# A change to a kernel

A Trainium2 kernel in raw Bass. Each change is traced through the code before it is run; then its result is given, and at the end why.

## The inputs

From the reference program:

~~~python
kernel_name = 'mk_gnn_ffn_d1_gnn_r8_6b59af'
~~~

The reference program's inputs, by name, type and shape:

~~~text
x: float32 [1250, 512]
src: int32 [20000]
dst: int32 [20000]
L0_gnn_Wq: float32 [512, 2048]
L0_gnn_bq: float32 [2048]
L0_gnn_Wk: float32 [512, 2048]
L0_gnn_bk: float32 [2048]
L0_gnn_Wv: float32 [512, 2048]
L0_gnn_bv: float32 [2048]
L0_gnn_Wskip: float32 [512, 2048]
L0_gnn_bskip: float32 [2048]
L0_gnn_Wlin: float32 [2048, 512]
L0_gnn_blin: float32 [512]
L0_gnn_gamma: float32 [512]
L0_gnn_beta: float32 [512]
L0_ffn_and_w1: float32 [160, 160]
L0_ffn_and_b1: float32 [160]
L0_ffn_and_w2: float32 [160, 160]
L0_ffn_and_b2: float32 [160]
L0_ffn_or_w1: float32 [160, 160]
L0_ffn_or_b1: float32 [160]
L0_ffn_or_w2: float32 [160, 160]
L0_ffn_or_b2: float32 [160]
L0_ffn_xor_w1: float32 [160, 160]
L0_ffn_xor_b1: float32 [160]
L0_ffn_xor_w2: float32 [160, 160]
L0_ffn_xor_b2: float32 [160]
~~~

## The kernel

This version passes the check below. Parts that the changes do not touch are left out, as marked.

~~~python
from contextlib import ExitStack
import numpy as np
import concourse.bass as bass
from concourse import mybir
F32 = mybir.dt.float32
F32R = mybir.dt.float32r
BF16 = mybir.dt.bfloat16
F16 = mybir.dt.float16
I32 = mybir.dt.int32
U16 = mybir.dt.uint16
U8 = mybir.dt.uint8
ALU = mybir.AluOpType
ACT = mybir.ActivationFunctionType
AX_X = mybir.AxisListType.X
N = 1250
E = 20000
D = 512
H = 4
P = 128
R = 128
NT = -(-N // R)
ER = 125
# ... lines 23 to 33 stand in the diff
RING = 13
MARGIN = 2
SCALE = 1.0 / float(np.sqrt(D))
MASKED = 1.0e30
EPS = 1e-5
BANK = 512
HID = 160
FEAT = 6
OPS = 3
ROW_FEAT = 2 * FEAT
FEAT_ROWS = 3 * OPS * ROW_FEAT
Z_LOW = 80
# ... lines 46 to 49 left out
COLS = [(0, 512), (512, 512), (1024, N - 1024)]
PLANES = 6
NP = -(-N // PLANES)
# ... lines 53 to 56 left out
PT_GROUPS = [(0, 4), (4, 4), (8, 2)]
# ... lines 58 to 61 left out
def window(d):
    share = E * R // N
# ... lines 64 to 87 left out
def graph_layer(nc, x, src, dst, weights, bias_cols, blin, gamma, beta, mlp_w1, mlp_w2, mlp_b2, out):
    mats = nc.dram_tensor("products", [2 * H, P, 2, KC, D], F32).ap()
    with ExitStack() as ctx:
        at = [(nc.sbuf_base + 511) // 512 * 512]
        sizes = {F32: 4, F32R: 4, I32: 4, BF16: 2, F16: 2, U16: 2}
        def put(name, shape, dt):
            t = nc.alloc_sbuf_tensor_at(name, shape, dt, offset=at[0])
            at[0] += (int(np.prod(shape[1:])) * sizes[dt] + 31) // 32 * 32
            return t
        def sem(name):
            return ctx.enter_context(nc.semaphore(name))
        xT_at = at[0]
        xT = [put(f"xT_{s}", [P, KC, XW], F32R) for s in ("hi", "lo")]
# ... lines 101 to 105 left out
        ident = put("ident", [P, P], F32)
# ... lines 107 to 142 left out
        node_id = put("node_id", [P, XW], F16)
# ... lines 144 to 161 left out
        again_src = stage[1][:].rearrange("p k n -> p (k n)").bitcast(BF16)[:, 0:N]
        uv_rows = stage[0][0:2 * H, 0:2, :]
        rows = stage[0][0:4, 2, :]
        cd_rows = stage[1][0:2 * H].rearrange("p k n -> p (k n)")[:, 0:XW]
# ... lines 166 to 179 left out
        feat3 = put("feat3", [P, 3, OPS, ROW_FEAT], F32R)
        featT = put("featT", [FEAT_ROWS, R], F32R)
        feat_hi = put("feat_hi", [P, 2, FEAT], F32R)
        feat_lo = put("feat_lo", [P, 2, FEAT], F32R)
        z_low = [put(f"z_low{i}", [P, Z_LOW], F32) for i in range(2)]
        junk = put("junk", [P, D], BF16)
        assert at[0] <= first_at + 2 * 2 * PLANES * NP, at[0] - first_at
        at[0] = arena
        tail_at = at[0]
        mbuf = put("mbuf", [P, 2, KC, D], F32R)
        gbuf = put("gbuf", [P, 2, KC, D], F32R)
        tT = put("tT", [P, 2, KC, T_SLOTS, P], F32R)
# ... lines 192 to 198 stand in the diff
        beta_bc = put("beta_bc", [P, D], F32)
        w2_bc = put("w2_bc", [P, OPS * HID], F32)
        w1_parts = put("w1_parts", [FEAT_ROWS, 2, OPS * HID], F32R)
        b2_bc = put("b2_bc", [P, OPS], F32)
        xres_at = at[0]
        xres = [put(f"xres{i}", [P, D], F32) for i in range(2)]
        centred = put("centred", [P, D], F32)
        tail_end = at[0]
        at[0] = xres_at
        w1_raw = put("w1_raw", [FEAT_ROWS, 2, OPS * HID], F32)
        assert at[0] <= xres_at + 2 * 4 * D
        at[0] = tail_end
        assert at[0] <= arena + 2 * KC * D * 4, at[0] - arena
        ps_s = ctx.enter_context(nc.psum_tensor("ps_s", [P, 3 * BANK], F32))
        ps_t = ctx.enter_context(nc.psum_tensor("ps_t", [P, 2, BANK], F32))
        ps_o = ctx.enter_context(nc.psum_tensor("ps_o", [P, BANK], F32))
        ps_r = ctx.enter_context(nc.psum_tensor("ps_r", [P, 2, BANK], F32))
        wbank = [ps_t[:, 0, :], ps_t[:, 1, :], ps_o[:, :], ps_r[:, 0, :]]
        ps_brow = ps_r[0:4, 1, :]
        ps_uv = ps_s[0:2 * H, BANK:3 * BANK].rearrange("p (a n) -> p a n", a=2)
        ps_uvT = [ps_s[:, BANK * (1 + a):BANK * (1 + a) + KC * 2 * H] for a in range(2)]
        ps_bcast = [ps_s[0:R, 2 * BANK:3 * BANK], ps_r[0:R, 1, :]]
        ps_cd = ps_s[0:R, 0:NT * 2 * H].rearrange("p (t s h) -> p t h s", s=2, h=H)
        ps_cc = ps_s[0:R, NT * 2 * H:NT * 2 * H + H]
        ps_total = ps_s[0:1, BANK:BANK + NT * SUMS]
# ... lines 224 to 249 left out
        xt_done, xt_hi, xt_free = sem("xt_done"), sem("xt_hi"), sem("xt_free")
        bias_parts, uv_done, uv_saved, uvT_done = (sem("bias_parts"), sem("uv_done"), sem("uv_saved"),
                                                   sem("uvT_done"))
        pads_ready = sem("pads_ready")
        g0_ready, g0_taken = sem("g0_ready"), sem("g0_taken")
        cd_rows_done, cd_rows_saved, cd_done, cd_ready = (sem("cd_rows_done"), sem("cd_rows_saved"),
                                                          sem("cd_done"), sem("cd_ready"))
        brow_done, brow_saved, bcast_done, bcast_saved = (sem("brow_done"), sem("brow_saved"),
                                                          sem("bcast_done"), sem("bcast_saved"))
        skip_done, skip_free = sem("skip_done"), sem("skip_free")
        rot_done, rot_hi, rot_free = sem("rot_done"), sem("rot_hi"), sem("rot_free")
        scores_done, mask_ready, top_ready = sem("scores_done"), sem("mask_ready"), sem("top_ready")
# ... lines 262 to 267 stand in the diff
        z_mean, z_square, z_rstd, z_scale = sem("z_mean"), sem("z_square"), sem("z_rstd"), sem("z_scale")
        rows_marked, w1_ready = sem("rows_marked"), sem("w1_ready")
        z_low_ready, choice_ready, gate_ready = sem("z_low_ready"), sem("choice_ready"), sem("gate_ready")
        feat_ready, featT_done, featT_ready = sem("feat_ready"), sem("featT_done"), sem("featT_ready")
        o_scaled, o_ready = sem("o_scaled"), sem("o_ready")
        block = ctx.enter_context(nc.Block())
        def ps_feat(t):
            return ps_t[0:FEAT_ROWS, (t + 1) % 2, 2 * R:3 * R]
        def x_tile(t):
            return x_aside[0:R, t, :] if t < X_ASIDE else acc[0:R, t, :]
        def raw(n):
            return early[n - 2] if n in (2, 3) else stage[n % 2]
# ... lines 280 to 286 stand in the diff
        for last in (False, True):
            for t in range(NT - 2):
                fill[last, "y", t] = t
            c = NT - 2
            saved = NT - 2
            for k in range(NT + 6):
                if last and 0 <= k - 5 < NT:
                    fill[last, "hid", k - 5] = c
                    c += 2
                for job in t_jobs.get(k, []) + ([] if last else next_jobs.get(k, [])):
                    fill[last, "t", job] = c
# ... lines 298 to 304 left out
                    saved += 1
        LAST_Y = fill[False, "y", NT - 1]
        LAST_T = fill[False, "t", t_jobs[7][-1]]
        def side_fills(last, k):
            jobs = t_jobs.get(k, []) + ([] if last else next_jobs.get(k, []))
            return [(fill[last, "t", job], *job) for job in jobs]
        def t_part(g, part):
            a, w = T_GROUPS[g]
            return ([part], w) if w == 4 else ([2 * part, 2 * part + 1], w)
        def t_slice(s, c, g):
            a, w = T_GROUPS[g]
# ... lines 316 to 321 stand in the diff
            return g0[:, bass.ds(h, 1), c]
        def cd_col(h, d):
            return cd[0:R, d, bass.ds(h, 1)]
        def rot(h, local):
            return 4 + 20 * h + local
        @block.sync
        def _(sp):
            for k in range(KC):
                for n in range(2):
                    sp.dma_start(stage[n][:, k, :], weights[n][0][:, k, :]).then_inc(first_in[n][k], 16)
            sp.dma_start(bcol[:], bias_cols).then_inc(bias_in, 16)
            for n in (3, 2):
                sp.dma_start(early[n - 2][:], weights[n][0]).then_inc(early_in[n - 2], 16)
            for i, ends in enumerate((src, dst)):
# ... lines 336 to 342 left out
            sp.dma_start(acc[0:LAST_ROWS, NT - 1, :], x[full:N, :]).then_inc(x_in, 16)
# ... lines 344 to 367 left out
            def load_x(t):
                rows = min(R, N - R * t)
                sp.dma_start(xres[t % 2][0:rows, :], x[R * t:R * t + rows, :]).then_inc(xres_in[t % 2], 16)
            def store(t):
                rows = min(R, N - R * t)
# ... lines 373 to 385 left out
        def _(pool):
            nc.gpsimd.iota(node_id[0:ER, :], [[1, XW]], base=0, channel_multiplier=0,
                           allow_small_or_imprecise_dtypes=True).then_inc(ids_ready, 1)
            nc.gpsimd.memset(ones[:], 1.0).then_inc(pool_step, 1)
            nc.gpsimd.memset(ident[:], 0.0).then_inc(pool_step, 1)
# ... lines 391 to 395 left out
            nc.gpsimd.affine_select(out=ident[:], in_=ident[:], compare_op=ALU.not_equal, fill=1.0, base=0,
# ... lines 397 to 410 left out
            def link(ins):
                steps[0] += 1
                ins.then_inc(pool_step, 1)
                pool.wait_ge(pool_step, steps[0])
            def factors(t, ready):
                link(nc.gpsimd.tensor_scalar(veps[0:R, t], mv[0:R, t, 1], EPS, None, ALU.add))
                link(nc.gpsimd.tensor_tensor(rstd[0:R, t], veps[0:R, t], eps_pow[0:R, t], ALU.pow))
                link(nc.gpsimd.tensor_tensor(nmr[0:R, t], mv[0:R, t, 0], rstd[0:R, t], ALU.mult))
# ... lines 419 to 427 left out
            link(nc.gpsimd.memset(row_mask[:, 0:1], 1.0))
            for base, way in ((-OPS * ROW_FEAT, 1), (2 * OPS * ROW_FEAT - 1, -1)):
                link(nc.gpsimd.affine_select(out=row_mask[:, 0:1], in_=row_mask[:, 0:1], compare_op=ALU.is_ge,
# ... lines 431 to 433 left out
            def inverse_spread(t, square, ready):
                link(nc.gpsimd.tensor_scalar(veps[0:R, t:t + 1], stats[0:R, t, square:square + 1], 1.0 / D, EPS,
# ... lines 436 to 448 left out
            def choice(t):
                z, w = z_low[t % 2], s_w[t % 2]
                pool.wait_ge(z_low_ready, t + 1)
                link(nc.gpsimd.tensor_scalar(s_flag, z[0:R, 1:4], 0.5, None, ALU.is_gt))
                nc.gpsimd.tensor_copy(w[:, 0:1], s_flag[:, 0:1])
                link(nc.gpsimd.tensor_scalar(s_act, s_flag[:, 0:1], -1.0, 1.0, ALU.mult, ALU.add))
                link(nc.gpsimd.tensor_tensor(w[:, 1:2], s_act, s_flag[:, 1:2], ALU.mult))
                link(nc.gpsimd.tensor_tensor(w[:, 2:3], s_act, w[:, 1:2], ALU.subtract))
                nc.gpsimd.tensor_tensor(s_act, w[:, 2:3], s_flag[:, 2:3], ALU.mult).then_inc(choice_ready, 1)
            def gates(t):
                z, w, gate, b2 = z_low[t % 2], s_w[t % 2], s_gate[t % 2], s_b2[t % 2]
                pool.wait_ge(choice_ready, t + 1)
                link(nc.gpsimd.tensor_tensor(s_act, s_act, w[:, 2:3], ALU.subtract))
                nc.gpsimd.tensor_tensor(s_part, w, b2_bc[0:R, :], ALU.mult)
                nc.gpsimd.tensor_scalar(gate, z[0:R, 0:1], 0.5, 2.0, ALU.is_ge, ALU.mult)
                link(nc.gpsimd.tensor_scalar(s_act, s_act, 1.0, None, ALU.add))
                nc.gpsimd.tensor_tensor(gate, s_act, gate, ALU.mult)
                link(nc.gpsimd.tensor_tensor(b2, s_part[:, 0:1], s_part[:, 1:2], ALU.add))
# ... lines 467 to 480 left out
        def _(act):
            def split_hi(p, odd):
                for n in operands(p):
                    if n % 2 == odd:
# ... lines 485 to 492 left out
                        nc.scalar.activation(opnd[n % 4][0][:], raw(n)[:], ACT.Copy).then_inc(hi_ready[odd], 1)
            def pack_counts(d):
# ... lines 495 to 498 left out
                nc.scalar.activation(packed[0:R, :], ps_s[0:R, 0:NP], ACT.Copy).then_inc(packed_ready, 1)
            def save_counts(d):
                act.wait_ge(nibbles_ready, d + 1)
                planes = count[0:R, d, :].rearrange("p (b two n) -> p two b n", two=2, n=NP)
                for half in range(2):
                    digits = nibble[half][0:R, :].bitcast(U8).rearrange("p (n b) -> p b n", b=4)
                    nc.scalar.activation(planes[:, half], digits[:, 0:PLANES // 2, :], ACT.Copy,
                                         accum_out=planesum[0:R, d, half:half + 1]).then_inc(count_saved, 1)
                top_byte = packed[0:R, :].bitcast(U8).rearrange("p (n b) -> p b n", b=4)[:, 3, :]
                nc.scalar.activation(spill[0:R, :], top_byte, ACT.Copy,
                                     accum_out=planesum[0:R, d, 2:3]).then_inc(count_saved, 1)
            def save_product_hi(p, i):
                h, kind = divmod(p, 3)
                if kind == K_PROD:
                    if h == 0:
                        act.wait_ge(prod_done, 4 * p + i + 1)
                        act.wait_ge(prod_free, 4 * p + i)
                        nc.scalar.activation(acc[:, i, :], wbank[bank_of("P", p, i)], ACT.Copy).then_inc(prod_free, 1)
                    if h == H - 1:
                        act.wait_ge(prod_free, 4 * p + i + 1)
                        act.wait_ge(prod_out[i], 32 * H)
                        nc.scalar.activation(prod[0][:, i, :], acc[:, i, :], ACT.Copy).then_inc(prod_hi, 1)
# ... lines 521 to 524 left out
                nc.scalar.activation(prod[0][:, i, :], wbank[bank_of("P", p, i)],
                                     ACT.Copy).then_inc(prod_hi, 1)
            def turned_hi(t):
                act.wait_ge(xt_done, t + 1)
                nc.scalar.activation(xT[0][:, :, R * t:R * t + R],
                                     wbank[bank_of("T", t)].rearrange("p (k r) -> p k r", k=KC),
                                     ACT.Copy).then_inc(xt_hi, 1)
            def norm_x(t):
                if t == 0:
                    act.wait_ge(ln_rstd, 1)
                nc.scalar.activation(x_tile(t), x_tile(t), ACT.Identity, scale=rstd[0:R, t:t + 1],
                                     bias=nmr[0:R, t:t + 1]).then_inc(xn_ready, 1)
            for k in range(KC):
                for n in range(2):
                    act.wait_ge(first_in[n][k], 16)
                    nc.scalar.activation(opnd[n][0][:, k, :], stage[n][:, k, :], ACT.Copy).then_inc(first_hi, 1)
# ... lines 541 to 558 left out
                        norm_x(t)
            def mask(d):
                nc.scalar.activation(maskb[0:R, :], count[0:R, d, 0:N], ACT.Relu, scale=-MASKED,
                                     bias=big[0:R, 0:1]).then_inc(mask_ready, 1)
            def rotating_hi(h, local, kind, a):
                r = rot(h, local)
                act.wait_ge(rot_done, r + 1)
                if kind == "y":
                    nc.scalar.activation(y[:, 0, a, :], ps_r[:, local % 2, :], ACT.Copy).then_inc(rot_hi, 1)
                    return
                parts, w = t_part(*a)
                for j, c in enumerate(parts):
# ... lines 571 to 584 stand in the diff
                act.wait_ge(h_mean, t + 1)
                nc.scalar.activation(junk[0:R, :], acc[0:R, t, :], ACT.Square, scale=-1.0, bias=mv[0:R, t, 0:1],
                                     accum_out=stats[0:R, t, 1:2]).then_inc(h_square, 1)
            def z_squares(t):
                act.wait_ge(res_ready, t + 1)
                nc.scalar.activation(mv[0:R, t, 1:2], stats[0:R, t, 2:3], ACT.Copy, scale=1.0 / D).then_inc(z_mean, 1)
                act.wait_ge(z_mean, t + 1)
                nc.scalar.activation(junk[0:R, :], acc[0:R, t, :], ACT.Square, scale=-1.0, bias=mv[0:R, t, 1:2],
                                     accum_out=stats[0:R, t, 3:4]).then_inc(z_square, 1)
            def scale_rows(t):
                act.wait_ge(z_scale, t + 1)
                act.wait_ge(z_low_ready, t + 1)
                nc.scalar.activation(acc[0:R, t, :], acc[0:R, t, :], ACT.Identity, scale=stats[0:R, t, 4:5],
                                     bias=nmr[0:R, t:t + 1]).then_inc(o_scaled, 1)
            def feat_copy(t):
                act.wait_ge(featT_done, t + 1)
                nc.scalar.activation(featT[:], ps_feat(t), ACT.Copy).then_inc(featT_ready, 1)
            def take_g0(h):
                nc.scalar.activation(g0_now[:], g0_row(h), ACT.Copy).then_inc(g0_taken, 1)
                act.wait_ge(g0_taken, h + 1)
            act.wait_ge(g0_ready, 1)
            take_g0(0)
            for c in range(KC):
                rotating_hi(0, c - KC, "t", (0, c))
            act.wait_ge(count_final, 1)
            mask(0)
            def head(h, last):
                for t in range(NT - 2):
                    rotating_hi(h, t, "y", t)
                for d in range(NT + 5 if last else NT + 2):
                    n = NT * h + d
                    if last and 0 <= d - 4 < NT:
# ... lines 617 to 629 stand in the diff
                            mask((d + 1) % NT)
                    if not last and d == NT:
                        take_g0(h + 1)
                    for local, g, half in side_fills(last, d):
                        rotating_hi(h, local, "t", (g, half))
                    if d < 2:
# ... lines 636 to 643 stand in the diff
        @block.vector
        def _(dve):
            steps = [0]
            def link(ins):
                steps[0] += 1
                ins.then_inc(dve_step, 1)
                dve.wait_ge(dve_step, steps[0])
            def split_lo(p, odd):
                for n in operands(p):
                    if n % 2 == odd:
                        dve.wait_ge(hi_ready[odd], n // 2)
                        nc.vector.tensor_tensor(opnd[n % 4][1][:], raw(n)[:], opnd[n % 4][0][:].bitcast(F32),
                                                ALU.subtract).then_inc(split_ready[odd], 1)
# ... lines 657 to 676 left out
            def skip_lo(i):
                dve.wait_ge(prod_hi, 8 * H + i + 1)
                nc.vector.tensor_tensor(prod[1][:, i, :], acc[:, i, :], prod[0][:, i, :].bitcast(F32),
                                        ALU.subtract).then_inc(ksplit_ready, 1)
            def save_product(p, some):
                h, kind = divmod(p, 3)
                for i in some:
# ... lines 684 to 688 left out
                        nc.vector.tensor_tensor(a, wbank[bank_of("P", p, i)], a, ALU.add).then_inc(prod_free, 1)
                        continue
                    dve.wait_ge(prod_hi, 4 * (2 * h + kind) + i + 1)
                    ins = nc.vector.tensor_tensor(prod[1][:, i, :], wbank[bank_of("P", p, i)], prod[0][:, i, :].bitcast(F32),
                                                  ALU.subtract)
                    ins.then_inc(prod_free, 1)
            def edge_places():
                dve.wait_ge(edges_in, 32 * len(EDGE_ROWS))
                dve.wait_ge(ids_ready, 1)
                link(nc.vector.tensor_copy(edge_f[0:ER], edge_i[0:ER]))
                source, place = edge_f[0:ER, 0, :], at_plane[0:ER, :]
                link(nc.vector.tensor_scalar(place, source, -float(NP // 2), 1.0 / NP, ALU.add, ALU.mult))
                link(nc.vector.tensor_scalar(place, place, ROUND, None, ALU.add))
                link(nc.vector.tensor_scalar(place, place, ROUND, None, ALU.subtract))
                nc.vector.scalar_tensor_tensor(out=edge_p[0:ER, 0, :], in0=place, scalar=-float(NP), in1=source,
                                               op0=ALU.mult, op1=ALU.add)
                link(nc.vector.tensor_scalar(weight_i[0:ER, :], place, 4 * 2.0 ** 23, ONE_BITS, ALU.mult, ALU.add))
# ... lines 706 to 715 left out
            def turned_lo(t):
                dve.wait_ge(xt_hi, t + 1)
                nc.vector.tensor_tensor(xT[1][:, :, R * t:R * t + R],
                                        wbank[bank_of("T", t)].rearrange("p (k r) -> p k r", k=KC),
                                        xT[0][:, :, R * t:R * t + R].bitcast(F32),
                                        ALU.subtract).then_inc(xt_free, 1)
# ... lines 722 to 726 left out
            for k in range(KC):
                for n in range(2):
                    dve.wait_ge(first_hi, 2 * k + n + 1)
                    nc.vector.tensor_tensor(opnd[n][1][:, k, :], stage[n][:, k, :], opnd[n][0][:, k, :].bitcast(F32),
                                            ALU.subtract).then_inc(first_lo, 1)
            dve.wait_ge(early_in[1], 16)
            dve.wait_ge(consts_ready, 1)
            for k in range(KC):
                diagonal = early[1][:, k, P * k:P * k + P]
                ins = nc.vector.tensor_tensor(diagonal, diagonal, ident[:], ALU.add)
# ... lines 737 to 739 left out
            for b in range(4):
# ... lines 741 to 747 left out
                link(nc.vector.tensor_copy(hi, both))
                link(nc.vector.tensor_tensor(lo, both, hi.bitcast(F32), ALU.subtract))
            link(nc.vector.tensor_tensor(bprod[:], bcol[:, 0, :], bcol[:, 1, :], ALU.mult))
# ... lines 751 to 753 left out
            for job in JOBS:
# ... lines 755 to 762 left out
                if p == LAST_G + 2 and i == 0:
                    dve.wait_ge(uvT_done, 1)
                    link(nc.vector.tensor_reduce(g0[:].rearrange("p h k -> p k h"), ps_uvT[1].rearrange(
                        "p (k h s) -> p k h s", k=KC, s=2), AX_X, ALU.add))
                    link(nc.vector.tensor_reduce(u_full[:], ps_uvT[0].rearrange("p (k h s) -> p k h s", k=KC, s=2),
                                                 AX_X, ALU.add))
                    link(nc.vector.tensor_copy(u_parts[:, :, 0, :], u_full[:]))
                    nc.vector.tensor_tensor(u_parts[:, :, 1, :], u_full[:], u_parts[:, :, 0, :].bitcast(F32),
                                            ALU.subtract).then_inc(g0_ready, 1)
# ... lines 772 to 787 left out
                if p == 3 * H - 1:
# ... lines 789 to 791 left out
                    if i == 2:
                        dve.wait_ge(cd_rows_done, 1)
                        dve.wait_ge(split_ready[1], 5 * H // 2 - 1)
                        nc.vector.tensor_copy(cd_rows, ps_s[0:2 * H, 0:XW]).then_inc(cd_rows_saved, 1)
# ... lines 796 to 802 left out
            link(nc.vector.tensor_reduce(cd[0:R], ps_cd, AX_X, ALU.add))
# ... lines 804 to 806 left out
            link(nc.vector.tensor_reduce(bytesum[:], ps_total.rearrange("p (t b) -> p b t", b=SUMS), AX_X,
                                         ALU.add))
            nc.vector.tensor_scalar(bytesum[:, SUMS - 1:], bytesum[:, SUMS - 1:], 1.0e6, None,
                                    ALU.mult).then_inc(pt_free, 1)
            dve.wait_ge(pt_free, 1)
            link(nc.vector.tensor_reduce(total[:], bytesum[:], AX_X, ALU.add))
            link(nc.vector.tensor_scalar(total[:], total[:], float(E), None, ALU.not_equal))
# ... lines 814 to 819 left out
            link(nc.vector.tensor_reduce(rowsum[0:R, :], planesum[0:R, :, 0:SUMS - 1], AX_X, ALU.add))
            dve.wait_ge(total_ready, 1)
            missed = dve.value_load(total_i[0:1, 0:1], min_val=0, max_val=1)
            with dve.If(missed > 0):
                for d in range(NT):
                    def rows_again(t):
                        nc.vector.tensor_scalar(again_src[0:ER, :], node_id[0:ER, 0:N],
# ... lines 827 to 835 left out
                    nc.vector.tensor_reduce(rowsum[0:R, d:d + 1], ps_s[0:R, 0:N], AX_X, ALU.add)
                    nc.vector.tensor_copy(count[0:R, d, 0:N], ps_s[0:R, 0:N]).then_inc(again_saved, 1)
# ... lines 838 to 849 left out
            def rotating_lo(h, local, kind, a, last=False):
                dve.wait_ge(rot_hi, rot(h, highs.get((last, local), local)) + 1)
                if kind == "y":
                    nc.vector.tensor_tensor(y[:, 1, a, :], ps_r[:, local % 2, :],
                                            y[:, 0, a, :].bitcast(F32), ALU.subtract).then_inc(rot_free, 1)
                    return
                g, part_, head = a
                parts, w = t_part(g, part_)
                for j, c in enumerate(parts):
                    ins = nc.vector.scalar_tensor_tensor(
                        out=t_slice(1, c, g), in0=t_bank(local, g, j),
# ... lines 861 to 878 stand in the diff
                                               in1=acc[0:R, d, :], op0=ALU.mult, op1=ALU.add,
                                               **total_out).then_inc(acc_ready, 1)
            tails = [0]
            def chain(ins):
                tails[0] += 1
                ins.then_inc(tail_step, 1)
                dve.wait_ge(tail_step, tails[0])
            def split_w1():
                dve.wait_ge(tail_in, 5 * 16)
                dve.wait_ge(rows_marked, 1)
                nc.vector.memset(feat_lo[0:R].bitcast(F32), 0.0)
# ... lines 890 to 892 left out
                chain(nc.vector.tensor_tensor(w1_raw[:], w1_raw[:], w1_parts[:].bitcast(F32), ALU.subtract))
# ... lines 894 to 898 left out
            def centre(t):
                dve.wait_ge(h_mean, t + 1)
                chain(nc.vector.scalar_tensor_tensor(out=centred[0:R, :], in0=acc[0:R, t, :], scalar=mv[0:R, t, 0:1],
                                                     in1=gamma_bc[0:R, :], op0=ALU.subtract, op1=ALU.mult))
# ... lines 903 to 908 left out
            def features(t):
                z = z_low[t % 2]
                dve.wait_ge(z_rstd, t + 1)
                nc.vector.tensor_scalar(z[0:R, :], acc[0:R, t, 0:Z_LOW], mv[0:R, t, 1:2], rstd[0:R, t:t + 1],
                                        ALU.subtract, ALU.mult).then_inc(z_low_ready, 1)
# ... lines 914 to 920 left out
                nc.vector.tensor_tensor(feat_lo[0:R, :, 2:5], flags, feat_hi[0:R, :, 2:5].bitcast(F32), ALU.subtract)
# ... lines 922 to 936 left out
            def results(t):
                local = fill[True, "hid", t]
                for r in range(2):
                    dve.wait_ge(rot_done, rot(H - 1, local + r) + 1)
                    hid = ps_r[0:R, (local + r) % 2, 0:OPS * HID]
                    nc.vector.scalar_tensor_tensor(out=hid, in0=hid, scalar=0.0, in1=w2_bc[0:R, :], op0=ALU.max,
                                                   op1=ALU.mult, accum_out=s_sel[:, r:r + 1]).then_inc(rot_free, 1)
                dve.wait_ge(rot_free, rot(H - 1, local + 1) + 1)
                dve.wait_ge(gate_ready, t + 1)
                chain(nc.vector.tensor_scalar(s_sel, s_sel, s_b2[t % 2], 0.0, ALU.add, ALU.max))
                chain(nc.vector.tensor_scalar(s_sel, s_sel, 15.0, ROUND, ALU.min, ALU.add))
                for r in range(2):
                    ins = nc.vector.tensor_scalar(hot[:, 16 * r:16 * r + 16], nib_id[0:R, :], s_sel[:, r:r + 1],
                                                  s_gate[t % 2], ALU.is_equal, ALU.mult)
                chain(ins)
                dve.wait_ge(o_scaled, t + 1)
                o = acc[0:R, t, LO_HI_OUT:LO_HI_OUT + 32]
# ... lines 954 to 966 stand in the diff
                        features(d - 4)
                    if d < NT:
# ... lines 969 to 975 stand in the diff
                        nc.vector.tensor_tensor(shift[0:R, d:d + 1], top[0:R, d:d + 1], cd_col(h, d),
                                                ALU.add).then_inc(shift_ready, 1)
                        dve.wait_ge(shift_ready, n + 1)
                        nc.vector.tensor_scalar(nbias[0:R, d:d + 1], cd_col(h, d), shift[0:R, d:d + 1],
# ... lines 980 to 990 stand in the diff
                        nc.vector.tensor_scalar(zcl[0:R, d:d + 1], zsum[0:R, d:d + 1], 1.0e-30, None,
# ... lines 992 to 1005 stand in the diff
                head(h, False)
            head(H - 1, True)
        @block.tensor
        def _(pe):
            def mm3(out_, a, b, start, stop):
                nc.tensor.matmul(out_, a[0], b[0], start=start, stop=False)
                nc.tensor.matmul(out_, a[0], b[1], start=False, stop=False)
                return nc.tensor.matmul(out_, a[1], b[0], start=False, stop=stop)
            def bank_free(*job):
                before = JOBS.index(job) - KC
                if before >= 0 and JOBS[before][0] == "T":
# ... lines 1017 to 1049 left out
            def turn_x(t):
                bank_free("T", t)
                pe.wait_ge(xn_ready, t + 1)
                for k in range(KC):
                    ins = nc.tensor.transpose(wbank[bank_of("T", t)][:, R * k:R * k + R],
                                              x_tile(t)[:, P * k:P * k + P], ident[0:R, 0:R])
                ins.then_inc(xt_done, 1)
            def uv_parts(h, wq, wk):
                if h == 0:
                    pe.wait_ge(bias_parts, 1)
                for a, (w, b) in enumerate(((wq, 1), (wk, 0))):
# ... lines 1061 to 1076 left out
            def cd_by_rows():
# ... lines 1078 to 1080 left out
                for c, w in COLS[0:2] + [(COLS[2][0], XW - COLS[2][0])]:
                    for k in range(KC):
                        for s in range(2):
                            ins = nc.tensor.matmul(ps_s[0:2 * H, c:c + w],
# ... lines 1085 to 1088 left out
            def count_part(d, i):
                if d and i == 0:
                    pe.wait_ge(packed_ready, d)
                for t in quarter(window(d), i):
                    pe.wait_ge(onehot_ready, t + 1)
                    a = R * windows_of(t).index(d)
                    nc.tensor.matmul(ps_s[0:R, 0:NP], onehot_dst[t % RING][0:ER, a:a + R],
# ... lines 1096 to 1099 left out
            for job in JOBS[KC:]:
                if job[0] == "T":
                    turn_x(job[1])
                    continue
                _, p, i = job
                block(p, i)
                if p == LAST_G + 1 and i == KC - 1:
                    pe.wait_ge(uv_saved, 1)
                    for a in range(2):
                        for k in range(KC):
                            ins = nc.tensor.transpose(ps_uvT[a][:, 2 * H * k:2 * H * k + 2 * H],
                                                      uv_rows[:, a, P * k:P * k + P], ident[0:2 * H, 0:2 * H])
# ... lines 1112 to 1119 stand in the diff
                             stop=True).then_inc(total_done, 1)
            pe.wait_ge(brow_saved, 1)
            nc.tensor.matmul(ps_bcast[0], sel[:, 0, :], rows, start=True, stop=True)
            nc.tensor.matmul(ps_bcast[1], sel[:, 1, :], rows, start=True, stop=True).then_inc(bcast_done, 1)
            def skip_tile(t):
                if t >= 2:
                    pe.wait_ge(skip_free, t - 1)
                o = ps_o[0:R, :] if t % 2 == 0 else ps_r[0:R, 0, :]
                for k in range(KC):
                    ins = mm3(o, [xT[s][:, k, R * t:R * t + R] for s in range(2)],
                              [prod[s][:, k, :] for s in range(2)], k == 0, k == KC - 1)
                ins.then_inc(skip_done, 1)
# ... lines 1132 to 1137 left out
            with pe.If(missed > 0):
                pe.wait_ge(bcast_saved, 2)
                for d in range(NT):
                    if d:
                        pe.wait_ge(again_saved, d)
                    def step(t, start, stop):
                        pe.wait_ge(again_ready, ET * d + t + 1)
                        for c, w in COLS:
                            ins = nc.tensor.matmul(ps_s[0:R, c:c + w], onehot_dst[0][0:ER, 0:R],
# ... lines 1147 to 1154 left out
            def score_side(h, local, g, part_, first=False):
                r = rot(h, local)
# ... lines 1157 to 1160 left out
                for j, c in enumerate(parts):
                    for k in range(KC):
                        ins = mm3(t_bank(local, g, j),
# ... lines 1164 to 1166 left out
            def values(h, local, t):
                pe.wait_ge(rot_free, rot(h, local) - 1)
                for k in range(KC):
                    ins = mm3(ps_r[:, local % 2, :], [xT[s][:, k, P * t:P * t + P] for s in range(2)],
                              [mbuf[:, s, k, :] for s in range(2)], k == 0, k == KC - 1)
                ins.then_inc(rot_done, 1)
            def scores(h, d, cols, last):
                n = NT * h + d
                if cols[0] == 0:
                    pe.wait_ge(top_ready, n + 1)
                    if d == 0:
                        pe.wait_ge(rot_free, rot(h, 0))
                    if d in (4, 8):
                        pe.wait_ge(rot_free, rot(h, fill[last, "t", t_jobs[d - 1][-1]] + 1))
                for c, w in [COLS[i] for i in cols]:
                    for k in range(KC):
                        ins = mm3(ps_s[:, c:c + w], [tT[:, s, k, T_SLOT[d], :] for s in range(2)],
                                  [xT[s][:, k, c:c + w] for s in range(2)], k == 0, k == KC - 1)
                if cols[-1] == len(COLS) - 1:
                    ins.then_inc(scores_done, 1)
            def transposes(h, d, groups):
                n = NT * h + d
# ... lines 1189 to 1202 stand in the diff
            def hidden(t):
                pe.wait_ge(w1_ready, 1)
                pe.wait_ge(featT_ready, t + 1)
                for r in range(2):
                    local = fill[True, "hid", t] + r
# ... lines 1208 to 1227 stand in the diff
            for c in range(KC):
                score_side(0, c - KC, 0, c, first=c < 2)
            pe.wait_ge(bcast_saved, 2)
            pe.wait_ge(cd_ready, 1)
            pe.wait_ge(count_final, 1)
            def head(h, last):
                pe.wait_ge(m_in, 16 * (h + 1))
                for t in range(NT - 2):
                    values(h, t, t)
                for d in range(NT + 5 if last else NT + 2):
                    if d < NT:
                        scores(h, d, [0], last)
# ... lines 1240 to 1246 stand in the diff
                    if d < NT:
                        scores(h, d, [1, 2], last)
                    if last and 0 <= d - 5 < NT and not NT <= d < NT + 2:
                        hidden(d - 5)
                    if d != NT + 1:
                        for local, g, half in side_fills(last, d):
                            if g == 0:
                                pe.wait_ge(g_in, 16 * (h + 2))
                            score_side(h, local, g, half)
# ... lines 1256 to 1263 stand in the diff
            head(H - 1, True)
_INS = ["x", "src", "dst", "Wq", "Wk", "Wv", "Wlin", "Wskip", "biases", "blin", "gamma", "beta", "mlp_w1",
        "mlp_w2", "mlp_b2"]
def kernel(**inputs):
    import concourse.bacc as _bacc
    from concourse.bass_utils import run_bass_kernel_spmd as _run
    def g(name):
        return np.ascontiguousarray(inputs[name])
    def rows_first(w):
        return np.ascontiguousarray(w.reshape(H, KC, P, D).transpose(0, 2, 1, 3))
    ops = ("and", "or", "xor")
    w1 = [g(f"L0_ffn_{o}_w1") for o in ops]
# ... lines 1276 to 1301 left out
    out = nc.dram_tensor("out_0", (N, D), F32, kind="ExternalOutput").ap()
# ... lines 1303 to 1306 left out
~~~

## The check

Each version is built for the chip and then run in the instruction-level simulator with its race detector on. The run must end, and the outputs must be finite and agree with the reference within bounds. A version can fail by a data race, a semaphore race, a deadlock, NaN or inf, wrong values, a read of memory that it has not written, or a refusal by the build. The simulator fills memory that was never written with NaN and refuses most reads of bytes that still belong to an earlier tile.

## Change 1, to the kernel above

~~~diff
--- before.py
+++ after.py
@@ -23,11 +23,15 @@
 ET = E // ER
 KC = D // P
 T_GROUPS = [(0, 4), (4, 4), (8, 2)]
-T_SLOT = [2, 3, 4, 5, 0, 1, 2, 3, 4, 5]
-T_SLOTS = 6
+T_SLOT = [1, 2, 3, 4, 0, 1, 2, 3, 0, 1]
+T_SLOTS = 5
 T_COLS = [(0, 512), (512, 512), (1024, N - 1024)]
 NS = -(-N // P)
 XW = NS * P
+Q = 4
+QR = P // Q
+HALVES = [(0, NS // 2), (NS // 2, NS)]
+PE_TURNED = 2 * NT * (H - 1)
 LAST_ROWS = N - (NS - 1) * P
 SPARE = 2 * ER
 RESULTS = 3
@@ -192,7 +196,8 @@
         pT = put("pT", [P, 2, NS, P], F32R)
         y = put("y", [P, 2, NS, D], F32R)
         maskb = put("maskb", [P, N], BF16)
-        prob = [put(f"prob{i}", [P, N], F32) for i in range(2)]
+        prob = [put(f"prob{i}", [P, XW], F32) for i in range(2)]
+        whole = put("whole", [P, NS, P], F32)
         assert at[0] <= nc.sbuf_usable_end, at[0] - nc.sbuf_usable_end
         at[0] = arena
         gamma_bc = put("gamma_bc", [P, D], F32)
@@ -262,6 +267,7 @@
         shift_ready, nbias_ready, exp_done = sem("shift_ready"), sem("nbias_ready"), sem("exp_done")
         prob_ready, zcl_ready, zinv_ready = sem("prob_ready"), sem("zcl_ready"), sem("zinv_ready")
         pt_done, pt_hi, pt_free = sem("pt_done"), sem("pt_hi"), sem("pt_free")
+        turned = sem("turned")
         out_ps, acc_ready = sem("out_ps"), sem("acc_ready")
         h_mean, h_square, h_rstd = sem("h_mean"), sem("h_square"), sem("h_rstd")
         xb_ready, res_ready = sem("xb_ready"), sem("res_ready")
@@ -280,7 +286,7 @@
         def last_use(n):
             h, m = divmod(n, 5)
             return 3 * h + (0, 0, 1, 2, 2)[m]
-        t_jobs = {1: [(1, 0), (1, 1)], 3: [(1, 2), (1, 3)], 5: [(2, 0)], 7: [(2, 1)]}
+        t_jobs = {2: [(1, 0), (1, 1)], 3: [(1, 2), (1, 3)], 5: [(2, 0)], 7: [(2, 1)]}
         next_jobs = {NT: [(0, 0), (0, 1)], NT + 1: [(0, 2), (0, 3)]}
         fill = {}
         highs = {}
@@ -316,6 +322,8 @@
             return tT[:, s, c, T_SLOT[a]:T_SLOT[a] + w, :].rearrange("p t r -> p (t r)")[:, 0:T_COLS[g][1]]
         def t_bank(local, g, j):
             return ps_r[:, local % 2, T_GROUPS[g][1] * P * j:T_GROUPS[g][1] * P * j + T_COLS[g][1]]
+        def at_prob(last, d):
+            return prob[d % 2][0:R, 0:N]
         def g0_row(h):
             return g0[:, bass.ds(h, 1), :].rearrange("p h k -> p (h k)")
         def g0_col(h, c):
@@ -571,14 +579,19 @@
                     ins = nc.scalar.activation(t_slice(0, c, a[0]), t_bank(local, a[0], j), ACT.Identity,
                                                bias=g0_now[:, c:c + 1])
                 ins.then_inc(rot_hi, 1)
-            def pt_high(h, d, groups):
+            def pt_high(d, groups):
                 for j in groups:
                     a, w = PT_GROUPS[j]
-                    m = 3 * (NT * h + d) + j
-                    act.wait_ge(pt_done, m + 1)
+                    act.wait_ge(pt_done, 3 * d + j + 1)
                     nc.scalar.activation(pT[:, 0, a:a + w, 0:R],
                                          ps_t[:, (3 * d + j) % 2, 0:w * R].rearrange("p (k r) -> p k r", k=w),
                                          ACT.Copy).then_inc(pt_hi, 1)
+            def whole_high(h, d):
+                act.wait_ge(turned, NT * h + d + 1)
+                for g, (a, b) in enumerate(HALVES):
+                    act.wait_ge(out_ps, 2 * (NT * h + d) + g + 1)
+                    nc.scalar.activation(pT[:, 0, a:b, :],
+                                         whole[:, a:b, :], ACT.Copy).then_inc(pt_hi, 1)
             def h_squares(t):
                 act.wait_ge(acc_ready, NT * H + t + 1)
                 nc.scalar.activation(mv[0:R, t, 0:1], stats[0:R, t, 0:1], ACT.Copy, scale=1.0 / D).then_inc(h_mean, 1)
@@ -617,13 +630,13 @@
                         z_squares(d - 4)
                     if last and 0 <= d - 5 < NT:
                         feat_copy(d - 5)
-                    if 0 <= d - 2 < NT:
-                        pt_high(h, d - 2, [2])
+                    if last and 0 <= d - 2 < NT:
+                        pt_high(d - 2, [2])
                     if last and 0 <= d - 3 < NT:
                         h_squares(d - 3)
                     if d < NT:
                         act.wait_ge(nbias_ready, n + 1)
-                        nc.scalar.activation(prob[d % 2][0:R, :], prob[d % 2][0:R, :], ACT.Exp, scale=SCALE,
+                        nc.scalar.activation(at_prob(last, d), at_prob(last, d), ACT.Exp, scale=SCALE,
                                              bias=nbias[0:R, d:d + 1]).then_inc(exp_done, 1)
                         if not (last and d == NT - 1):
                             act.wait_ge(top_ready, n + 2)
@@ -636,8 +649,10 @@
                         rotating_hi(h, fill[last, "y", NT - 2 + d], "y", NT - 2 + d)
                     if last and 0 <= d - 4 < NT:
                         scale_rows(d - 4)
-                    if 0 <= d - 1 < NT:
-                        pt_high(h, d - 1, [0, 1])
+                    if last and 0 <= d - 1 < NT:
+                        pt_high(d - 1, [0, 1])
+                    if not last and 0 <= d - 1 < NT:
+                        whole_high(h, d - 1)
             with act.Fori(0, H - 1) as h:
                 head(h, False)
             head(H - 1, True)
@@ -861,18 +876,32 @@
                         scalar=g0_col(head, c), in1=t_slice(0, c, g).bitcast(F32),
                         op0=ALU.add, op1=ALU.subtract)
                 ins.then_inc(rot_free, 1)
-            def pt_low(h, d, groups):
+            def pt_low(d, groups):
                 for j in groups:
                     a, w = PT_GROUPS[j]
-                    m = 3 * (NT * h + d) + j
-                    dve.wait_ge(pt_hi, m + 1)
+                    dve.wait_ge(pt_hi, PE_TURNED + 3 * d + j + 1)
                     nc.vector.tensor_tensor(pT[:, 1, a:a + w, 0:R],
                                             ps_t[:, (3 * d + j) % 2, 0:w * R].rearrange("p (k r) -> p k r", k=w),
                                             pT[:, 0, a:a + w, 0:R].bitcast(F32),
                                             ALU.subtract).then_inc(pt_free, 1)
+            def turn(h, d, half):
+                blocks = prob[d % 2][:].rearrange("p (k r b) -> p r k b", r=Q, b=QR)
+                for r in (2 * half, 2 * half + 1):
+                    for q in range(Q):
+                        ins = nc.vector.transpose(whole[QR * r:QR * r + QR, :, QR * q:QR * q + QR],
+                                                  blocks[QR * q:QR * q + QR, r])
+                if half:
+                    ins.then_inc(turned, 1)
+            def whole_low(h, d):
+                for g, (a, b) in enumerate(HALVES):
+                    dve.wait_ge(pt_hi, 2 * (NT * h + d) + g + 1)
+                    nc.vector.tensor_tensor(pT[:, 1, a:b, :],
+                                            whole[:, a:b, :],
+                                            pT[:, 0, a:b, :].bitcast(F32),
+                                            ALU.subtract).then_inc(pt_free, 1)
             def add_out(h, d, last):
                 n = NT * h + d
-                dve.wait_ge(out_ps, n + 1)
+                dve.wait_ge(out_ps, len(HALVES) * (n + 2))
                 dve.wait_ge(zinv_ready, n + 1)
                 total_out = {"accum_out": stats[0:R, d, 0:1]} if last else {}
                 nc.vector.scalar_tensor_tensor(out=acc[0:R, d, :], in0=ps_o[0:R, :], scalar=zinv[0:R, d:d + 1],
@@ -954,13 +983,15 @@
                 nc.vector.tensor_tensor(o, o, hot, ALU.add).then_inc(o_ready, 1)
             for c in range(KC):
                 rotating_lo(0, c - KC, "t", (0, c, 0))
+            for i in range(2):
+                link(nc.vector.memset(prob[i][:, N:XW], 0.0))
             def head(h, last):
                 for t in range(NT - 2):
                     rotating_lo(h, t, "y", t, last)
                 for d in range(NT + 5 if last else NT + 2):
                     n = NT * h + d
-                    if 0 <= d - 2 < NT:
-                        pt_low(h, d - 2, [2])
+                    if last and 0 <= d - 2 < NT:
+                        pt_low(d - 2, [2])
                     if last and 0 <= d - 3 < NT:
                         centre(d - 3)
                     if last and 0 <= d - 4 < NT:
@@ -969,7 +1000,7 @@
                         dve.wait_ge(scores_done, n + 1)
                         dve.wait_ge(mask_ready, n + 1)
                         nc.vector.memset(total[:], 0.0)
-                        nc.vector.tensor_tensor_reduce(prob[d % 2][0:R, :], ps_s[0:R, 0:N], maskb[0:R, :], 1.0,
+                        nc.vector.tensor_tensor_reduce(at_prob(last, d), ps_s[0:R, 0:N], maskb[0:R, :], 1.0,
                                                        -0.1 * MASKED, ALU.subtract, ALU.max,
                                                        top[0:R, d:d + 1]).then_inc(top_ready, 1)
                         dve.wait_ge(top_ready, n + 2)
@@ -980,11 +1011,11 @@
                                                 SCALE, ALU.subtract, ALU.mult).then_inc(nbias_ready, 1)
                     if last and 0 <= d - 5 < NT:
                         results(d - 5)
-                    for local, g, half in side_fills(last, d):
-                        rotating_lo(h, local, "t", (g, half, h if g else h + 1), last)
+                    if not last and 0 <= d - 1 < NT:
+                        turn(h, d - 1, 1)
                     if d < NT:
                         dve.wait_ge(exp_done, n + 1)
-                        nc.vector.tensor_tensor_reduce(prob[d % 2][0:R, :], prob[d % 2][0:R, :],
+                        nc.vector.tensor_tensor_reduce(at_prob(last, d), at_prob(last, d),
                                                        count[0:R, d, 0:N], 1.0, 0.0, ALU.mult, ALU.add,
                                                        zsum[0:R, d:d + 1]).then_inc(prob_ready, 1)
                         dve.wait_ge(prob_ready, n + 1)
@@ -992,14 +1023,20 @@
                                                 ALU.max).then_inc(zcl_ready, 1)
                         dve.wait_ge(zcl_ready, n + 1)
                         nc.vector.reciprocal(zinv[0:R, d:d + 1], zcl[0:R, d:d + 1]).then_inc(zinv_ready, 1)
+                    for local, g, half in side_fills(last, d):
+                        rotating_lo(h, local, "t", (g, half, h if g else h + 1), last)
                     if d < 2:
                         rotating_lo(h, fill[last, "y", NT - 2 + d], "y", NT - 2 + d, last)
                     if last and 0 <= d - 3 < NT:
                         residual(d - 3)
                     if 2 <= d < NT + 2:
                         add_out(h, d - 2, last)
-                    if 0 <= d - 1 < NT:
-                        pt_low(h, d - 1, [0, 1])
+                    if last and 0 <= d - 1 < NT:
+                        pt_low(d - 1, [0, 1])
+                    if not last and 0 <= d - 1 < NT:
+                        whole_low(h, d - 1)
+                    if not last and d < NT:
+                        turn(h, d, 0)
                     if last and d == 2:
                         split_w1()
             with dve.Fori(0, H - 1) as h:
@@ -1112,8 +1149,10 @@
                     ins.then_inc(uvT_done, 1)
             pe.wait_ge(cd_rows_saved, 1)
             for t in range(NT):
-                nc.tensor.transpose(ps_s[0:R, 2 * H * t:2 * H * t + 2 * H], cd_rows[:, R * t:R * t + R],
-                                    ident[0:2 * H, 0:2 * H])
+                ins = nc.tensor.transpose(ps_s[0:R, 2 * H * t:2 * H * t + 2 * H], cd_rows[:, R * t:R * t + R],
+                                          ident[0:2 * H, 0:2 * H])
+                if t < len(HALVES):
+                    ins.then_inc(out_ps, 1)
             nc.tensor.matmul(ps_cc, ones[:, 0:R], bsum[:], start=True, stop=True).then_inc(cd_done, 1)
             pe.wait_ge(count_saved, SUMS * NT)
             nc.tensor.matmul(ps_total, ones[0:R, 0:1], planesum[0:R].rearrange("p t b -> p (t b)"), start=True,
@@ -1189,14 +1228,14 @@
                 pe.wait_ge(prob_ready, n + 1)
                 for j in groups:
                     a, w = PT_GROUPS[j]
-                    pe.wait_ge(pt_free, 3 * n + (2 if j == 2 else 1))
+                    pe.wait_ge(pt_free, PE_TURNED + 3 * d + (2 if j == 2 else 1))
                     for k in range(w):
                         rows = P if a + k < NS - 1 else LAST_ROWS
                         ins = nc.tensor.transpose(ps_t[0:rows, (3 * d + j) % 2, R * k:R * k + R],
                                                   prob[d % 2][0:R, P * (a + k):P * (a + k) + rows], ident[0:R, 0:R])
                     ins.then_inc(pt_done, 1)
             def turn_features(t):
-                pe.wait_ge(pt_free, min(3 * (NT * (H - 1) + t + 3) + 2, 3 * NT * H + 1))
+                pe.wait_ge(pt_free, PE_TURNED + min(3 * (t + 3) + 2, 3 * NT + 1))
                 pe.wait_ge(feat_ready, t + 1)
                 nc.tensor.transpose(ps_feat(t), feat3[0:R].rearrange("p s o f -> p (s o f)").bitcast(F32),
                                     ident[0:R, 0:R]).then_inc(featT_done, 1)
@@ -1208,20 +1247,23 @@
                     pe.wait_ge(rot_free, rot(H - 1, local) - 1)
                     nc.tensor.matmul(ps_r[0:R, local % 2, 0:OPS * HID], featT[:], w1_parts[:, r, :],
                                      start=True, stop=True).then_inc(rot_done, 1)
-            def outputs(h, d, hid=None):
+            def outputs(h, d, last, hid=None):
                 n = NT * h + d
-                pe.wait_ge(pt_free, 3 * n + 3)
+                pe.wait_ge(pt_free, PE_TURNED + 3 * d + 3 if last else 2 * n + 2)
                 pe.wait_ge(acc_ready, NT + n)
                 if d == 0:
                     pe.wait_ge(rot_free, rot(h, LAST_Y + 1))
                 for t in range(NS):
-                    if t == PT_GROUPS[2][0]:
-                        pe.wait_ge(pt_free, 3 * n + 4)
+                    if last and t == PT_GROUPS[2][0]:
+                        pe.wait_ge(pt_free, PE_TURNED + 3 * d + 4)
+                    if not last and t == HALVES[1][0]:
+                        pe.wait_ge(pt_free, 2 * n + 3)
                     if t == 3 and hid is not None:
                         hidden(hid)
                     ins = mm3(ps_o[:, :], [pT[:, s, t, :] for s in range(2)],
                               [y[:, s, t, :] for s in range(2)], t == 0, t == NS - 1)
-                ins.then_inc(out_ps, 1)
+                    if t in (HALVES[0][1] - 1, NS - 1):
+                        ins.then_inc(out_ps, 1)
             pe.wait_ge(g_in, 16)
             pe.wait_ge(skip_free, NT)
             pe.wait_ge(brow_saved, 1)
@@ -1240,7 +1282,7 @@
                     if not last and d == NT + 1:
                         for local, g, part_ in side_fills(last, d):
                             score_side(h, local, g, part_)
-                    if 0 <= d - 2 < NT:
+                    if last and 0 <= d - 2 < NT:
                         transposes(h, d - 2, [2])
                     if last and 0 <= d - 5 < NT:
                         turn_features(d - 5)
@@ -1256,8 +1298,8 @@
                     if d < 2:
                         values(h, fill[last, "y", NT - 2 + d], NT - 2 + d)
                     if 2 <= d < NT + 2:
-                        outputs(h, d - 2, d - 5 if last and d >= NT else None)
-                    if 0 <= d - 1 < NT:
+                        outputs(h, d - 2, last, d - 5 if last and d >= NT else None)
+                    if last and 0 <= d - 1 < NT:
                         transposes(h, d - 1, [0, 1])
             with pe.Fori(0, H - 1) as h:
                 head(h, False)
~~~

### Trace

1. Hunks in order.
 - Constants: `T_SLOT`/`T_SLOTS` go from 6 to 5 slots. New `Q=4`, `QR=32`, `HALVES=[(0,5),(5,10)]`, `PE_TURNED=2*10*3=60`.
 - SBUF: `prob` widens to XW=1280, `whole` is added, `tT` shrinks.
 - Semaphore `turned` is added.
 - `t_jobs` moves its first pair from step 1 to step 2.
 - `at_prob` returns columns 0:N.
 - ACT: `pt_high` only in the last head, `whole_high` in the others.
 - DVE: `pt_low` last head only; `turn` and `whole_low` otherwise; `add_out` waits a new count; pad memset added; side fills moved after the exp block.
 - PE: two early `out_ps` increments; `transposes` last head only; `outputs` waits and increments by halves.

2. Space. `tT` loses 2·4·128·4 = 4096 bytes. `prob` goes from 5024 to 5120 twice, +192. `whole` is 10·128·4 = 5120. The net is +1216 bytes per partition against `assert at[0] <= nc.sbuf_usable_end`. The allocations before `arena` are left out, so the total cannot be formed. This stays an unmeasured risk.

3. Slots of `tT`. Group 0 (d=0..3) has slots 1..4, group 1 (d=4..7) slots 0..3, group 2 (d=8,9) slots 0,1. Does group 1 overwrite a slot still needed? It fills at steps 2 and 3, overwriting d=0,1,2. PE issues `scores(h, 2, ...)` before step 2's `score_side`, MATMULs complete in program order by the Trainium skill's TensorE page, and ACT writes only after `rot_done`. d=3 reads slot 4, untouched. With the old step 1, d=2's slot would have been lost, so the move is needed. Group 2 at steps 5 and 7 overwrites d=4 and d=5, both scored by step 5. The next head's group 0 at step 10 follows d=9 (slot 1). `scores` at d=4 and 8 waits on `t_jobs[3]` and `t_jobs[7]`, keys that still exist.

4. Rotation order. y 0..7, then y8 at step 0 (local 8), y9 at step 1 (local 9), group 1 locals 10..13, group 2 14 and 15, next head 16..19 when not last. Total 20, matching `4 + 20 * h`. In `outputs`, d=0 waits `rot(h, LAST_Y + 1)`, the count after local 9 is freed. PE, ACT and DVE all take side fills before y within a step, and none coincide now. The `highs` lines are left out; the table is built by the same loop over `t_jobs`.

5. DVE side fills moved after `exp_done`: can this cycle? ACT issues `Exp` before `rotating_hi` in each step. PE at step 3 needs locals 10 and 11 freed, which DVE does at step 2 before `add_out`. In the last head, step 5 has hid locals 14,15 then t local 16: DVE runs `results` and then `rotating_lo`, PE runs `hidden` and then `score_side`. Same order, so no cycle.

6. `turn` arithmetic. `blocks[QR*q:QR*q+QR, r]` is [32,10,32], element (j,k,i) = prob[32q+j, 128k+32r+i]. The output slice is `whole[32r.., :, 32q..]`, also [32,10,32]. Independent 32×32 block transposes, as the VectorE page describes, give whole[32r+i,k,32q+j] = prob[32q+j,128k+32r+i], the full transpose. r=0,1 run with half 0, r=2,3 with half 1. There is one input, so the two-SBUF-input quadrant hang does not apply. Both sides are fp32 in SBUF; the Trainium skill does not state a dtype limit for this transpose.

7. Are prob columns 1250..1279 written first? `link(nc.vector.memset(prob[i][:, N:XW], 0.0))` writes both buffers before `head` and waits. All later writes use 0:N, so the pads remain zero. Could the memset hit a phase-one buffer still in use? It follows `rotating_lo(0, ...)`, which follows PE's `score_side`, itself after the skip tiles and `skip_free`. What exactly lies beneath is in left-out lines.

8. `prob` ordering. DVE waits `prob_ready, n + 1` before `turn(h, d, 0)`. `turn(h, d, 1)` is at step d+1, and the next overwrite of that buffer is DVE's own reduce at step d+2, with ACT's `Exp` behind `nbias_ready`. In the last head PE's `transposes(h, d-2, [2])` still precede `scores_done` of step d.

9. `whole` ordering. The last transpose increments `turned`; ACT waits NT·h+d+1; DVE reads after `pt_hi`, so its read of its own writes passes through semaphores instead of resting on queue order. `turn(h, d, 0)` overwrites after `whole_low(h, d-1)`, which waited `pt_hi` for both halves, so ACT's reads are finished. DVE's own last reads precede in its FIFO.

10. `pT` and `out_ps`. Transposes t=0,1 give count 2. `whole_high` n=0 waits 1 and 2: met. For n=1 it waits 3 and 4, the two halves of `outputs(0)`. For n=29 it waits 59 and 60, the halves of `outputs(28)`. `add_out` waits 2(n+2): 4 for n=0, 82 for n=39; the total is 2+80=82. PE is the only shown incrementer. The first-half increment sits at t=4, the last tile of (0,5).

11. `pt_free` and `pt_hi`. `pt_free` starts at 1 from `bytesum`. `whole_low(n)` brings it to 2n+2 and 2n+3, exactly the waits in `outputs`. After three heads it is 61, and the last head waits 60+3d+1, +2, +3, +4, the old offsets rebased. `turn_features` is rebased alike, its maximum 60+31=91 equal to the final count 61+30. `pt_hi` ends at 60, and `pt_low` waits 60+3d+j+1. `pt_done` is now incremented only in the last head and is counted from 3d+j+1.

12. Could the new chain deadlock? DVE step d+1: `add_out(d-1)` needs PE `outputs(d-1)`, which needs `whole_low(d-1)` from DVE step d and `acc_ready` from `add_out(d-2)`, also step d. `whole_low(d)` needs ACT `whole_high(d)`, which needs `turned` (earlier in DVE step d+1) and `outputs(d-1)`. All point backwards. The first trips, with `out_ps` pre-seeded, and step NT (`turn(h, 9, 1)`, `whole_low(h, 9)`) both run.

13. Head boundary. The last head's first `pt_high` follows PE transposes at step 1, issued after `outputs` n=29, so `pT` is free. `ps_t` is unused by the non-last heads' step loop, and its first transposes wait 61. Rows 98..127 of group 2 read banks already written by j=0. In the other heads rows 98..127 of `pT` tile 9 are zeros.

14. Weighing. No count or overlap fails on the printed lines. The riskiest new access is the overwriting of `pT` by `whole_high` while PE may read it, closed by `act.wait_ge(out_ps, 2 * (NT * h + d) + g + 1)`. What remains is the unknown space total (+1216 bytes) and the builder's acceptance of the three-dimensional fp32 transpose. The forecast is a pass.

Verdict before the run: it passes the check (chance of passing: 80 in 100).

### Result

The version failed with a data race.

~~~text
RaceCondition: Single-core race (core 0)
WRITE(whole_153) without proper synchronization with prior op READ(whole_153) which is DVE instruction #555, but this WRITE is only synchronized with DVE instructions through #552.
Prior Instruction I-2860 : DVE TensorTensor wait:S[pt_hi]>=R[DVE_tmp_2857] out=[dt.float32r@pT_148_set+1280:[[2560, 128], [1, 640]]] in=[dt.float32@whole_153_set:[[1280, 128], [1, 640]], dt.float32@pT_148_set:[[2560, 128], [1, 640]]] op=AluOpType.subtract  update:S[pt_free]++1
Current Instruction I-2865 : DVE StreamTranspose out=[dt.float32@whole_153_set:[[1280, 32], [128, 10], [1, 32]]] in=[dt.float32@prob1_152_set:[[1280, 32], [128, 10], [1, 32]]] 
~~~

## Trying a fix

The message names a write-after-read on one engine. Prior I-2860, DVE #555, is `whole_low` for its first half: 640 columns of `whole`, output at `pT` offset 1280, increment of `pt_free`. Current I-2865 is the first transpose of `turn(h, d, 0)`, reading `prob1`, so `d` is odd. DVE's waits cover only its instructions through #552: `pt_hi` orders the earlier transposes, but nothing after `whole_low(h, d - 1)` waits for its subtractions. The added call `turn(h, d, 0)` set this off; step 9 relied on queue order. A repair needs a wait covering both subtractions. With n = NT*h + d, `whole_low` for n-1 leaves `pt_free` at 2(n-1)+3 = 2n+1; for n = 0 the `bytesum` increment already gives 1. Waiting in half 0 covers half 1 too.

~~~diff
--- before.py
+++ after.py
@@ -887,4 +887,6 @@
             def turn(h, d, half):
                 blocks = prob[d % 2][:].rearrange("p (k r b) -> p r k b", r=Q, b=QR)
+                if half == 0:
+                    dve.wait_ge(pt_free, 2 * (NT * h + d) + 1)
                 for r in (2 * half, 2 * half + 1):
                     for q in range(Q):
~~~

The wait counts both subtractions that read `whole`, and all increments it needs come earlier in DVE's own order, so it cannot deadlock; across heads n=10 waits 21, reached by n=9. Reuse of `prob` is ordered already, since `whole_low` waits `pt_hi` behind `turned`. No space or increment count changes. Remaining risk is a later fault this one hid, likely at the head boundary, in the last head or in values; a pass is favoured. Chance of passing: 84 in 100.

The patched version passed the check.

The run confirms that the added wait removes the reported race and that no further fault shows in the check; the patched version was not run on a chip. The patch cures the fault: DVE starts overwriting `whole` only after both subtractions have completed. It gives up any overlap between the end of `whole_low` and the next half-0 transposes. The rest of the change stays, and the printed lines show no second place to mend.

## Why change 1 failed

The rule comes from the message: being earlier on DVE does not order an overwrite behind a read of the same bytes; a wait or an explicit drain must cover the earlier one. Before the change PE turned the tiles into `ps_t`, and its `pe.wait_ge(pt_free, ...)` covered DVE's last read of the bank.

Whether a chip would be harmed is unclear and not run. The VectorE page measures stale same-engine read-after-write and says an instruction that is not held starts earlier.

The trace in hindsight. Step 9 visited the right pair and closed it wrongly: "DVE's own last reads precede in its FIFO." It took queue order for completion order. The same step had noted that the subtraction's reads of DVE's own writes pass through semaphores (`turned`, then `pt_hi`), but it did not ask the same of the overwrite. Its `pt_hi` argument covers only ACT's reads of `whole`, because those increments precede the DVE subtraction.

Step 8 also leans on DVE order for the later overwrite of `prob`. The sound reason there is the chain `turned`, `whole_high`, `pt_hi`, on which `whole_low` waits before the next reuse of that buffer.

The count in step 11 was right and gives the threshold that the patched version waits for. Step 14's "No count or overlap fails on the printed lines" is false: the overwrite of `whole` fails on printed lines. The same step ranked the overwrite of `pT` as riskiest, although that access had a closing wait.

To carry over. When a change makes a compute instruction overwrite a buffer in raw Bass, look for a wait, direct or through a chain of semaphores, or an explicit drain, that covers the completion of every earlier reader before the next write, including when that reader is the writing engine itself. A semaphore raised before that read, such as `pt_hi` here, does not cover it.
